# Patch layernorm normalisation moved from the Vector engine to the Scalar engine, with the negated mean-times-rstd bias made on GpSimd

A Trainium2 kernel in raw Bass, reviewed for correctness before it was run.

## The reference

~~~python
import numpy as np
import jax
import jax.numpy as jnp
def _softmax(x, axis=-1):
    return jax.nn.softmax(x, axis=axis)
def _gelu(x):
    return jax.nn.gelu(x, approximate=True)
def _silu(x):
    return jax.nn.silu(x)
def _sigmoid(x):
    return jax.nn.sigmoid(x)
def _layernorm(x, axis=-1, eps=1e-05):
    m = jnp.mean(x, axis=axis, keepdims=True)
    v = jnp.var(x, axis=axis, keepdims=True)
    return (x - m) / jnp.sqrt(v + eps)
def _scatter_add(tgt, idx, src, axis=0):
    return tgt.at[idx].add(src)
def _segment_sum(src, seg, n):
    return jax.ops.segment_sum(src, seg, n)
kernel_name = 'mk_vit_tower_d1_tok_img1024_r4_202159'
def setup_inputs(seed: int=0):
    np.random.seed(seed)
    _w = jnp.asarray
    def _rec_inputs():
        import jax
        import jax.numpy as jnp
        _rk = jax.random.key(seed)
        x = -0.00016672 + 0.999947 * jax.random.normal(jax.random.fold_in(_rk, 1), (64, 3, 96, 96), jnp.float32)
        return x
    x = _rec_inputs()
    def _L0_tok_setup():
        import jax, jax.numpy as jnp
        import numpy as np
        B, C, H, W = (64, 3, 96, 96)
        P = 16
        NP = H // P * (W // P)
        PD = C * P * P
        ED = 256
        NCLS = 1
        def _layernorm(x, g, b, eps=1e-05):
            mu = jnp.mean(x, axis=-1, keepdims=True)
            var = jnp.mean(jnp.square(x - mu), axis=-1, keepdims=True)
            return (x - mu) * jax.lax.rsqrt(var + eps) * g + b
        key = jax.random.key(seed)
        ks = jax.random.split(key, 8)
        x = jax.random.normal(ks[0], (B, C, H, W), dtype=jnp.float32)
        ln1_g = jnp.ones((PD,), jnp.float32)
        ln1_b = jnp.zeros((PD,), jnp.float32)
        W_proj = jax.random.normal(ks[1], (PD, ED), jnp.float32) / np.sqrt(PD)
        b_proj = jnp.zeros((ED,), jnp.float32)
        ln2_g = jnp.ones((ED,), jnp.float32)
        ln2_b = jnp.zeros((ED,), jnp.float32)
        cls_token = jax.random.normal(ks[2], (1, NCLS, ED), jnp.float32)
        pos_emb = jax.random.normal(ks[3], (1, NP + NCLS, ED), jnp.float32)
        return {'x': x, 'ln1_g': ln1_g, 'ln1_b': ln1_b, 'W_proj': W_proj, 'b_proj': b_proj, 'ln2_g': ln2_g, 'ln2_b': ln2_b, 'cls_token': cls_token, 'pos_emb': pos_emb}
    _L0_tok_all = _L0_tok_setup()
    _L0_tok_in = {k: v for k, v in _L0_tok_all.items() if k in ('ln1_g', 'ln1_b', 'W_proj', 'b_proj', 'ln2_g', 'ln2_b', 'cls_token', 'pos_emb')}
    del _L0_tok_all
    def _L0_attn_setup():
        import jax, jax.numpy as jnp
        import numpy as np
        B, L, H = (8, 512, 256)
        MASK_IDENTITY = True
        key = jax.random.key(seed)
        ks = jax.random.split(key, 7)
        s = 1.0 / np.sqrt(H)
        return {'x': jax.random.normal(ks[0], (B, L, H), dtype=jnp.float32), 'Wq': jax.random.uniform(ks[1], (H, H), jnp.float32, -s, s), 'bq': jax.random.uniform(ks[2], (H,), jnp.float32, -s, s), 'Wk': jax.random.uniform(ks[3], (H, H), jnp.float32, -s, s), 'bk': jax.random.uniform(ks[4], (H,), jnp.float32, -s, s), 'Wv': jax.random.uniform(ks[5], (H, H), jnp.float32, -s, s), 'bv': jax.random.uniform(ks[6], (H,), jnp.float32, -s, s)}
    _L0_attn_all = _L0_attn_setup()
    _L0_attn_in = {k: v for k, v in _L0_attn_all.items() if k in ('Wq', 'bq', 'Wk', 'bk', 'Wv', 'bv')}
    del _L0_attn_all
    def _L0_ffn_setup():
        import jax, jax.numpy as jnp
        from jax import lax
        import numpy as np
        B, S, D, H, DO, E, K = (4, 512, 256, 1024, 256, 8, 2)
        CAP_FACTOR = 1.5
        LN_EPS = 1e-05
        key = jax.random.key(seed)
        ks = jax.random.split(key, 8)
        s_in = 1.0 / np.sqrt(D)
        s_h = 1.0 / np.sqrt(H)
        return {'x': jax.random.normal(ks[0], (B, S, D), dtype=jnp.float32), 'router_w': jax.random.normal(ks[1], (D, E), dtype=jnp.float32) * s_in, 'router_b': jnp.zeros((E,), dtype=jnp.float32), 'w1': jax.random.normal(ks[2], (E, D, H), dtype=jnp.float32) * s_in, 'b1': jnp.zeros((E, H), dtype=jnp.float32), 'w2': jax.random.normal(ks[3], (E, H, DO), dtype=jnp.float32) * s_h, 'b2': jnp.zeros((E, DO), dtype=jnp.float32), 'ln_g': jnp.ones((DO,), dtype=jnp.float32), 'ln_b': jnp.zeros((DO,), dtype=jnp.float32)}
    _L0_ffn_all = _L0_ffn_setup()
    _L0_ffn_in = {k: v for k, v in _L0_ffn_all.items() if k in ('router_w', 'router_b', 'w1', 'b1', 'w2', 'b2', 'ln_g', 'ln_b')}
    del _L0_ffn_all
    return {'x': x, 'L0_tok_ln1_g': _L0_tok_in['ln1_g'], 'L0_tok_ln1_b': _L0_tok_in['ln1_b'], 'L0_tok_W_proj': _L0_tok_in['W_proj'], 'L0_tok_b_proj': _L0_tok_in['b_proj'], 'L0_tok_ln2_g': _L0_tok_in['ln2_g'], 'L0_tok_ln2_b': _L0_tok_in['ln2_b'], 'L0_tok_cls_token': _L0_tok_in['cls_token'], 'L0_tok_pos_emb': _L0_tok_in['pos_emb'], 'L0_attn_Wq': _L0_attn_in['Wq'], 'L0_attn_bq': _L0_attn_in['bq'], 'L0_attn_Wk': _L0_attn_in['Wk'], 'L0_attn_bk': _L0_attn_in['bk'], 'L0_attn_Wv': _L0_attn_in['Wv'], 'L0_attn_bv': _L0_attn_in['bv'], 'L0_ffn_router_w': _L0_ffn_in['router_w'], 'L0_ffn_router_b': _L0_ffn_in['router_b'], 'L0_ffn_w1': _L0_ffn_in['w1'], 'L0_ffn_b1': _L0_ffn_in['b1'], 'L0_ffn_w2': _L0_ffn_in['w2'], 'L0_ffn_b2': _L0_ffn_in['b2'], 'L0_ffn_ln_g': _L0_ffn_in['ln_g'], 'L0_ffn_ln_b': _L0_ffn_in['ln_b']}
def reference(x, L0_tok_ln1_g, L0_tok_ln1_b, L0_tok_W_proj, L0_tok_b_proj, L0_tok_ln2_g, L0_tok_ln2_b, L0_tok_cls_token, L0_tok_pos_emb, L0_attn_Wq, L0_attn_bq, L0_attn_Wk, L0_attn_bk, L0_attn_Wv, L0_attn_bv, L0_ffn_router_w, L0_ffn_router_b, L0_ffn_w1, L0_ffn_b1, L0_ffn_w2, L0_ffn_b2, L0_ffn_ln_g, L0_ffn_ln_b):
    import jax
    import jax.numpy as jnp
    def _L0_tok_ref(x, ln1_g, ln1_b, W_proj, b_proj, ln2_g, ln2_b, cls_token, pos_emb):
        import jax, jax.numpy as jnp
        import numpy as np
        B, C, H, W = (64, 3, 96, 96)
        P = 16
        NP = H // P * (W // P)
        PD = C * P * P
        ED = 256
        NCLS = 1
        def _layernorm(x, g, b, eps=1e-05):
            mu = jnp.mean(x, axis=-1, keepdims=True)
            var = jnp.mean(jnp.square(x - mu), axis=-1, keepdims=True)
            return (x - mu) * jax.lax.rsqrt(var + eps) * g + b
        b = x.shape[0]
        h, w = (H // P, W // P)
        patches = x.reshape(b, C, h, P, w, P)
        patches = patches.transpose(0, 2, 4, 3, 5, 1).reshape(b, h * w, P * P * C)
        z = _layernorm(patches, ln1_g, ln1_b)
        z = jnp.einsum('bnp,pe->bne', z, W_proj) + b_proj
        z = _layernorm(z, ln2_g, ln2_b)
        cls = jnp.broadcast_to(cls_token, (b, NCLS, ED))
        z = jnp.concatenate([cls, z], axis=1)
        z = z + pos_emb
        return z
    def _L0_attn_ref(x, Wq, bq, Wk, bk, Wv, bv):
        import jax, jax.numpy as jnp
        import numpy as np
        B, L, H = (8, 512, 256)
        MASK_IDENTITY = True
        q = jnp.einsum('blh,oh->blo', x, Wq) + bq
        k = jnp.einsum('blh,oh->blo', x, Wk) + bk
        v = jnp.einsum('blh,oh->blo', x, Wv) + bv
        hidden = q.shape[-1]
        attn = jnp.einsum('blh,bmh->blm', q / hidden, k)
        if MASK_IDENTITY:
            mask_value = -jnp.finfo(attn.dtype).max
            eye = jnp.eye(attn.shape[-1], dtype=bool)
            attn = jnp.where(eye[None, :, :], mask_value, attn)
        attn = jax.nn.softmax(attn, axis=-1)
        return jnp.einsum('blm,bmh->blh', attn, v)
    def _L0_ffn_ref(x, router_w, router_b, w1, b1, w2, b2, ln_g, ln_b):
        import jax, jax.numpy as jnp
        from jax import lax
        import numpy as np
        B, S, D, H, DO, E, K = (4, 512, 256, 1024, 256, 8, 2)
        CAP_FACTOR = 1.5
        LN_EPS = 1e-05
        Bx, Sx, Dx = x.shape
        N = Bx * Sx
        capacity = max(int(N * CAP_FACTOR / E), K)
        logits = jnp.einsum('bsd,de->bse', x, router_w) + router_b
        probs = jax.nn.softmax(logits, axis=-1)
        topv, topi = lax.top_k(probs, K)
        topv = topv / topv.sum(axis=-1, keepdims=True)
        flat_i = topi.reshape(-1)
        flat_v = topv.reshape(-1)
        mask = flat_i[None, :] == jnp.arange(E)[:, None]
        prio = jnp.where(mask, flat_v[None, :], -1.0)
        pv, pp = lax.top_k(prio, capacity)
        valid = pv > 0.0
        tok = jnp.where(valid, pp // K, 0)
        w = jnp.where(valid, pv, 0.0)
        x_flat = x.reshape(N, Dx)
        xin = x_flat[tok]
        h = jax.nn.gelu(jnp.einsum('ecd,edh->ech', xin, w1) + b1[:, None, :], approximate=False)
        out_e = jnp.einsum('ech,eho->eco', h, w2) + b2[:, None, :]
        out_e = out_e * w[..., None]
        out = jnp.zeros((N, DO), dtype=x.dtype)
        out = out.at[tok.reshape(-1)].add(out_e.reshape(-1, DO))
        out = out.reshape(Bx, Sx, DO)
        mu = out.mean(axis=-1, keepdims=True)
        var = out.var(axis=-1, keepdims=True)
        out = (out - mu) / jnp.sqrt(var + LN_EPS) * ln_g + ln_b
        return out
    h = _L0_tok_ref(x, L0_tok_ln1_g, L0_tok_ln1_b, L0_tok_W_proj, L0_tok_b_proj, L0_tok_ln2_g, L0_tok_ln2_b, L0_tok_cls_token, L0_tok_pos_emb)
    h = h + _L0_attn_ref(_layernorm(h, axis=-1), L0_attn_Wq, L0_attn_bq, L0_attn_Wk, L0_attn_bk, L0_attn_Wv, L0_attn_bv)
    h = h + _L0_ffn_ref(_layernorm(h, axis=-1), L0_ffn_router_w, L0_ffn_router_b, L0_ffn_w1, L0_ffn_b1, L0_ffn_w2, L0_ffn_b2, L0_ffn_ln_g, L0_ffn_ln_b)
    return h
_drawn_inputs = setup_inputs
def setup_inputs(seed=0):
    import zlib
    import numpy as np
    out = dict(_drawn_inputs(seed))
    spreads = {'L0_tok_ln1_g': (1.0, 0.2),
     'L0_tok_ln1_b': (0.0, 0.1),
     'L0_tok_b_proj': (0.0, 0.1),
     'L0_tok_ln2_g': (1.0, 0.2),
     'L0_tok_ln2_b': (0.0, 0.1),
     'L0_ffn_router_b': (0.0, 0.1),
     'L0_ffn_b1': (0.0, 0.1),
     'L0_ffn_b2': (0.0, 0.1),
     'L0_ffn_ln_g': (1.0, 0.2),
     'L0_ffn_ln_b': (0.0, 0.1)}
    factors = {'L0_attn_bq': 24.774, 'L0_attn_bk': 64.0}
    for name, (base, spread) in spreads.items():
        noise = np.random.default_rng([zlib.crc32(name.encode()), seed]).standard_normal(out[name].shape)
        drawn = base * np.exp(spread * noise) if base else spread * noise
        out[name] = jnp.asarray(drawn.astype(out[name].dtype))
    for name, factor in factors.items():
        out[name] = (out[name] * factor).astype(out[name].dtype)
    return out
~~~

## The kernel before

This version passed the check below.

Parts that the change does not touch are left out, as marked.

~~~python
from contextlib import ExitStack
import concourse.bass as bass
from concourse import mybir
fp32 = mybir.dt.float32
fp32r = mybir.dt.float32r
bf16 = mybir.dt.bfloat16
i32 = mybir.dt.int32
u32 = mybir.dt.uint32
u16 = mybir.dt.uint16
ALU = mybir.AluOpType
ACT = mybir.ActivationFunctionType
AX = mybir.AxisListType
EPS = 1e-5
MASKED = -3.0e38
def rep(ap, dim, n):
    shape = list(ap.shape)
    shape[dim] = n
    return ap.broadcast_to(shape)
def vit_tower(nc, x, ln1_g, ln1_b, w_proj, b_proj, ln2_g, ln2_b, cls_token, pos_emb,
              wq_t, bq, wk_t, bk, wv_t, bv, router_w, router_b, w1, b1, w2, b2, ln_g, ln_b, out):
    IMAGES, PATCHES, PD = x.shape
    ED = w_proj.shape[1]
    L = PATCHES + 1
    PER = 128 // L
    P = 112
    TILES = -(-IMAGES // PER)
    LIVE_LAST = (IMAGES - PER * (TILES - 1)) * L
    PC = PD // 128
    EC = ED // 128
    E, _, HID = w1.shape
    HC = HID // 128
    CAP = int(IMAGES * L * 1.5 / E)
    JT = -(-CAP // P)
    SLOTS = JT * P
    COLS = E * JT
    PAD = 24
    Q = 2 * TILES
    HALF = PD // 2
    TRASH = Q * P
    WAYS = 16
    SHIFTS = [12, 8, 4, 0]
    ctx = ExitStack()
    with ctx:
        def sb(name, shape, dt=fp32):
            return ctx.enter_context(nc.sbuf_tensor(name, shape, dt))
        def sem(name):
            return ctx.enter_context(nc.semaphore(name))
        x2_rows = nc.dram_tensor("x2_rows", [TILES * P, ED], fp32, kind="Internal").ap()
        y_rows = nc.dram_tensor("y_rows", [TRASH + COLS * P, ED], fp32, kind="Internal").ap()
# ... lines 50 to 77 left out
        stage = sb("stage", [128, 2 * EC * HID])
        xin = stage[0:P, 0:2 * PD].rearrange("p (s f) -> p s f", s=2)
        xn = stage[0:P, 2 * PD:4 * PD].rearrange("p (s f) -> p s f", s=2)
        w1r = stage[:, 0:EC * HID].rearrange("p (c h) -> p c h", c=EC)
        w2r = stage[:, EC * HID:2 * EC * HID].rearrange("p (k o) -> p k o", k=HC)
# ... lines 83 to 89 left out
        ZT = 14
        FILLS = -(-Q // ZT)
        zero = scratch
        GATES = PAD * P
# ... lines 94 to 100 left out
        xstat = sb("xstat", [P, 2, 6])
        xmv = sb("xmv", [P, 2])
        zstat = sb("zstat", [P, 6])
        zmv = sb("zmv", [P, 2])
        zn = sb("zn", [P, ED])
        hstat = sb("hstat", [P, 6])
        hmv = sb("hmv", [P, 2])
        x1 = sb("x1", [P, 2, ED])
        x1T = sb("x1T", [128, 2, EC * P])
        qkT = sb("qkT", [128, 2 * EC, P])
        v = sb("v", [P, 2, ED])
        masked = sb("masked", [P, P])
        smax = sb("smax", [P, 1])
        nmax = sb("nmax", [P, 1])
        prob = sb("prob", [P, P])
        psumr = sb("psumr", [P, 2])
        rinv = sb("rinv", [P, 1])
        probT = sb("probT", [P, P])
        gstat = sb("gstat", [P, 6])
        gmv = sb("gmv", [P, 2])
        x2 = sb("x2", [P, 2, ED])
        x2T = sb("x2T", [128, EC * P])
        rs = sb("rs", [P, 4, 2])
        H = sb("H", [P, TILES, ED])
        LG = sb("LG", [P, E, TILES])
        erev = sb("erev", [P, E, TILES])
        eqm = sb("eqm", [P, E, TILES])
        oh1 = sb("oh1", [P, E, TILES])
        oh2 = sb("oh2", [P, E, TILES])
        lg2 = sb("lg2", [P, E, TILES])
        m12 = sb("m12", [P, 2, TILES])
        f12 = sb("f12", [P, 2, TILES])
        dl = sb("dl", [P, TILES])
        ed = sb("ed", [P, TILES])
        warm = sb("warm", [P, 1])
        gate = sb("gate", [P, 2, TILES])
        valid = sb("valid", [P, TILES])
        V = sb("V", [P, E, PAD])
        V2 = sb("V2", [P, E, TILES])
        pidx = sb("pidx", [128, 1], i32)
        way = sb("way", [128, 1])
        nextd = sb("nextd", [128, len(SHIFTS)])
        cand = sb("cand", [128, 2 * len(SHIFTS)])
# ... lines 144 to 180 left out
        WS = EC * HID
# ... lines 182 to 189 left out
        wph, wpl = (halves[:, 4 * WS + k * PC * ED:4 * WS + (k + 1) * PC * ED]
                    .rearrange("p (c e) -> p c e", c=PC) for k in range(2))
        gst = sb("gst", [P, 2, JT], u32)
        dst = sb("dst", [P, 2, JT], u32)
        xgh = sb("xgh", [128, EC, SLOTS], fp32r)
        xgl = sb("xgl", [128, EC, SLOTS], fp32r)
        hr = wproj.rearrange("p c e -> p (c e)")[:, 0:2 * SLOTS].rearrange("p (s r) -> p s r", s=2)
        yin = halves[0:P, 0:Q * ED].bitcast(fp32).rearrange("p (q f) -> p q f", q=Q)
        ystat = sb("ystat", [P, 2, 6])
        ymv = sb("ymv", [P, 2, 2])
        yrs = sb("yrs", [P, 2, 2])
        pz = ctx.enter_context(nc.psum_tensor("pz", [128, 2, 512], fp32))
        pall = ctx.enter_context(nc.psum_tensor("pall", [128, 6, 512], fp32))
        def bank(b):
            return pz[:, b, :] if b < 2 else pall[:, b - 2, :]
        def pall_half(a, b, which):
            return pall[:, a:b, 0:4 * P].bitcast(u16).rearrange("p b (r h) -> p b r h", h=2)[:, :, :, which]
        c_w = sem("c_w"); c_g = sem("c_g"); c_a = sem("c_a"); c_l = sem("c_l"); c_pool = sem("c_pool"); c_dve = sem("c_dve"); c_pe = sem("c_pe")
        s_zero = sem("s_zero"); s_xz = sem("s_xz"); s_fill = sem("s_fill")
        x_in = [sem("x_in0"), sem("x_in1")]
        x_st = sem("x_st"); x_mv = sem("x_mv"); x_rs0 = sem("x_rs0"); x_rs = sem("x_rs"); x_n = sem("x_n")
        xT_ps = sem("xT_ps"); xT_sb = sem("xT_sb"); z_ps = sem("z_ps"); xT_lo = sem("xT_lo"); wp_hi = sem("wp_hi"); c_zb = sem("c_zb")
        z_st = sem("z_st"); z_mv = sem("z_mv"); z_rs0 = sem("z_rs0"); z_rs = sem("z_rs"); z_n = sem("z_n")
        h_g = sem("h_g"); h_ok = sem("h_ok")
        h_st = sem("h_st"); h_mv = sem("h_mv"); h_rs0 = sem("h_rs0"); h_rs = sem("h_rs"); x1_ok = sem("x1_ok")
        x1T_ps = sem("x1T_ps"); x1T_sb = sem("x1T_sb"); qk_ps = sem("qk_ps"); v_ps = sem("v_ps")
        qk_sb = sem("qk_sb"); v_sb = sem("v_sb"); s_ps = sem("s_ps"); s_msk = sem("s_msk"); s_nmx = sem("s_nmx")
        p_ok = sem("p_ok"); pT_ps = sem("pT_ps"); pT_sb = sem("pT_sb"); o_ps = sem("o_ps")
        r_inv = sem("r_inv"); g_h = sem("g_h"); g_st = sem("g_st"); g_mv = sem("g_mv")
        g_rs0 = sem("g_rs0"); g_rs = sem("g_rs"); x2_ok = sem("x2_ok")
        x2_out = [sem("x2_out0"), sem("x2_out1")]
        x2T_ps = sem("x2T_ps"); x2T_sb = sem("x2T_sb"); l_ps = sem("l_ps"); l_sb = sem("l_sb")
        d_seq = sem("d_seq")
        r_dl = sem("r_dl"); r_ed = sem("r_ed"); r_V = sem("r_V"); r_VT = sem("r_VT"); r_high = sem("r_high"); r_won = sem("r_won")
        r_n = sem("r_n"); r_pick = sem("r_pick"); r_thr = sem("r_thr"); r_ge = sem("r_ge"); r_pos = sem("r_pos")
        r_lo = sem("r_lo"); r_hi = sem("r_hi"); r_val = sem("r_val"); r_list = sem("r_list"); r_idx = sem("r_idx")
        w1_in = sem("w1_in"); w2_in = sem("w2_in")
        w1_hi = sem("w1_hi"); w1_lo = sem("w1_lo"); w2_hi = sem("w2_hi"); w2_lo = sem("w2_lo")
        i_st = sem("i_st")
        i_dst = sem("i_dst")
        g_in = [[sem(f"g_in{a}_{b}") for b in range(JT)] for a in range(2)]
# ... lines 231 to 244 left out
        turn = {}
        def plain(eng, *waits):
            for w, n in waits:
                need(eng, w, n)
# ... lines 249 to 252 left out
        N_W, N_G, N_A, N_L = 16 * 4, 16 * 4 * PER, 16 * 8, 16 * 4
        SKEW = 5
        STEPS = TILES + SKEW
# ... lines 256 to 278 left out
        def _(sp):
            def load_x(t, par):
                n = min(PER, IMAGES - PER * t) if isinstance(t, int) else PER
                for m in range(PER):
                    if m < n:
                        src = x[PER * t + m] if isinstance(t, int) else \
                            x[bass.ds(t * PER + m, 1)].rearrange("a r f -> (a r) f")
                        sp.dma_start(xin[m * L + 1:(m + 1) * L, par, :], src).then_inc(x_in[par], 16)
            yz = y_rows[0:TRASH, :].rearrange("(p q) f -> p q f", q=Q)
            x2_v = x2_rows.rearrange("(p t) f -> p t f", t=TILES)
# ... lines 289 to 299 left out
            def step(i, par):
                t = i + 2
                if live(t):
                    need(sp, x_n, i + 1)
                    load_x(t, par)
                t = i - 4
# ... lines 306 to 326 left out
            def load_w2(e):
                src = w2[e:e + 1] if isinstance(e, int) else w2[bass.ds(e, 1)]
                sp.dma_start(w2r[:, :, :], src.rearrange("a (k p) o -> p (a k) o", p=128)).then_inc(w2_in, 16)
            sp.wait_ge(x_n, TILES)
            sp.wait_ge(xT_ps, TILES)
            sp.wait_ge(z_ps, TILES)
            load_w1(0)
# ... lines 334 to 343 left out
            PAIRS = TILES // 2
# ... lines 345 to 369 left out
            t = TILES - 2
            sp.wait_ge(o_ok, TILES)
            rows_ = PER * L
            for a, b, k in ((0, 96, 0), (96, rows_, 0), (0, 32, 1), (32, LIVE_LAST, 1)):
                sp.dma_start(out[(t + k) * rows_ + a:(t + k) * rows_ + b, :], yo[a:b, k, :]).then_inc(o_out[0], 16)
            sp.wait_ge(o_out[0], 32 * (PAIRS // 2) + 64)
            sp.wait_ge(o_out[1], 32 * (PAIRS // 2))
            for par in range(2):
                sp.wait_ge(x2_out[par], 16 * (TILES // 2))
                sp.wait_ge(y_out[par], 16 * JT * E // 2)
        @block.scalar
        def _(act):
            def load(done, dst_, src):
                nc.scalar.dma_start(dst_, src).then_inc(done, 16)
            load(c_w, wproj[:, :, :], w_proj.rearrange("(c p) e -> p c e", p=128))
            load(c_w, ln1g[:, :], ln1_g)
            load(c_w, ln1b[:, :], ln1_b)
            load(c_w, bproj[:, :], b_proj)
            act.wait_ge(c_pool, 1)
            nc.scalar.copy(ones2[:, :], onesrow[:, 0:P])
            act.wait_ge(c_w, N_W)
            for c in range(PC):
                a = nc.scalar.activation(wph[:, c, :], wproj[:, c, :], ACT.Copy, scale=ln1g[:, c:c + 1])
            a.then_inc(wp_hi, 1)
            load(c_a, wq[:, :, :], wq_t.rearrange("(c p) o -> p c o", p=128))
            load(c_a, wk[:, :, :], wk_t.rearrange("(c p) o -> p c o", p=128))
            load(c_a, wv[:, :, :], wv_t.rearrange("(c p) o -> p c o", p=128))
            load(c_a, bqk[:, 0:EC], bq)
            load(c_a, bqk[:, EC:2 * EC], bk)
            load(c_a, bvb[:, :], rep(bv, 0, P))
            load(c_a, rw[:, :, :], router_w.rearrange("(c p) e -> p c e", p=128))
            load(c_a, rbb[:, :], rep(router_b, 0, P))
            def step(i, par):
                t = i - 3
                if live(t):
                    need(act, s_nmx, t + 1)
                    need(act, pT_ps, t)
                    need(act, r_inv, t - 1)
                    nc.scalar.activation(prob[:, :], masked[:, :], ACT.Exp, bias=nmax[:, 0:1], scale=1.0 / ED,
                                         accum_out=psumr[:, (par + 1) % 2:(par + 1) % 2 + 1]).then_inc(p_ok, 1)
                t = i
                if live(t):
                    need(act, xT_ps, t + 1)
                    need(act, z_ps, t)
                    nc.scalar.copy(xnTh.rearrange("p (b r) -> p b r", b=2), pz[:, :, 0:3 * P]).then_inc(xT_sb, 1)
                if isinstance(i, int) and i == 2:
                    act.wait_ge(c_a, N_A)
                t = i - 2
                if live(t):
                    need(act, qk_ps, t + 1)
                    need(act, s_ps, t)
                    for c in range(2 * EC):
                        a = nc.scalar.activation(qkT[:, c, :], bank(3)[:, c * P:(c + 1) * P], ACT.Identity,
                                                 bias=bqk[:, c:c + 1])
                    a.then_inc(qk_sb, 1)
                t = i - 3
                if live(t):
                    need(act, pT_ps, t + 1)
                    need(act, o_ps, t)
                    nc.scalar.copy(probT[:, :], bank(5)[0:P, 0:P]).then_inc(pT_sb, 1)
                t = i - 1
                if live(t):
                    need(act, x1T_ps, t + 1)
                    need(act, v_ps, t - 1)
                    nc.scalar.copy(x1T[:, (par + 1) % 2, :], bank(6)[:, 0:EC * P]).then_inc(x1T_sb, 1)
                t = i - 4
                if live(t):
                    need(act, x2T_ps, t + 1)
                    need(act, l_ps, t)
                    nc.scalar.copy(x2T[:, :], bank(4)[:, 0:EC * P]).then_inc(x2T_sb, 1)
            pipeline(act, step, 6, 22)
            act.wait_ge(r_dl, 1)
            nc.scalar.activation(ed[:, :], dl[:, :], ACT.Exp).then_inc(r_ed, 1)
            for k in range(2):
                act.wait_ge(r_VT, k + 1)
                nc.scalar.copy(highh[:, k * GATES // 2:(k + 1) * GATES // 2].rearrange("p (b r) -> p b r", b=3),
                               pall_half(3 * k, 3 * k + 3, 1)).then_inc(r_high, 1)
            act.wait_ge(c_l, N_L)
            def w1_high(e):
                act.wait_ge(w1_in, 16 * e + 16)
                need(act, u_ps, e * HC)
# ... lines 451 to 460 left out
            def gelu(e, k):
# ... lines 462 to 464 left out
                nc.scalar.activation(hr[:, k % 2, :], bank(k % 4)[:, 0:SLOTS], ACT.Gelu,
                                     bias=col(b1t, u)).then_inc(u_sb, 1)
            def expert(e, last=False):
                w2_high(e, 0)
# ... lines 469 to 483 left out
            def first_choice(q, par, k, first=False):
# ... lines 485 to 489 left out
                nc.scalar.activation(ya[:, k, :], tile_of(yin, t * 2), ACT.Copy,
                                     scale=col(wtok[:, 0, :], t)).then_inc(a_ok, 1)
            def scaled(q, k, first=False):
                t = q * 2 + k
                act.wait_ge(c_d, t + 1)
                act.wait_ge(c_rs, q + 1)
                if not first:
                    act.wait_ge(o_ok, t - 1)
                nc.scalar.activation(yu[:, k, :], yd[:, k, :], ACT.Copy, scale=yrs[:, 1, k:k + 1]).then_inc(u_ok, 1)
            for k in range(2):
                first_choice(0, 0, k, True)
# ... lines 501 to 518 left out
        def _(pe):
# ... lines 520 to 526 left out
            def step(i, par):
                odd = (par + 1) % 2
                t = i
                if live(t):
                    need(pe, x_n, t + 1)
                    need(pe, xT_lo, t)
                    for c in range(PC):
                        m = nc.tensor.transpose(bank(c // 3)[:, (c % 3) * P:(c % 3 + 1) * P],
                                                xn[:, par, c * 128:(c + 1) * 128], ident[0:P, 0:P])
                    m.then_inc(xT_ps, 1)
                if isinstance(i, int) and i == 2:
                    pe.wait_ge(c_a, N_A)
# ... lines 539 to 582 left out
                if live(t):
# ... lines 584 to 586 left out
                    need(pe, g_h, t)
                    nc.tensor.matmul(bank(7)[0:P, 0:ED], probT[:, :], v[:, odd, :], start=True, stop=True)\
                        .then_inc(o_ps, 1)
                t = i - 2
# ... lines 591 to 598 left out
                if live(t):
                    need(pe, x1_ok, t + 1)
                    need(pe, x1T_sb, t)
                    for c in range(EC):
                        m = nc.tensor.transpose(bank(6)[:, c * P:(c + 1) * P],
                                                x1[:, odd, c * 128:(c + 1) * 128], ident[0:P, 0:P])
                    m.then_inc(x1T_ps, 1)
                t = i - 4
# ... lines 607 to 687 left out
        def _(dve):
            V_ = nc.vector
            V_.memset(xin[:, :, :], 0.0).then_inc(s_xz, 1)
            V_.memset(g2m[:, :], 0.0)
            V_.memset(posb[:, :], 0.0)
            V_.memset(posadd[:, :], 0.0).then_inc(s_zero, 1)
            V_.memset(V[:, :, :], 0.0)
            dve.wait_ge(c_w, N_W)
            dve.wait_ge(c_pool, 1)
            V_.tensor_copy(ln1bb[:, :, :], rep(ln1b[:, :].rearrange("p (c a) -> p c a", a=1), 2, 2)).then_inc(c_dve, 1)
            def stats_x(t, par):
                three = 48
                if isinstance(t, int):
                    n = sum(min(PER, IMAGES - PER * s) for s in range(par, t + 1, 2))
                    dve.wait_ge(x_in[par], 16 * n)
                else:
                    dve.wait_ge(x_in[par], (t - par + 2) * (three // 2))
                for hlf in range(2):
                    m = V_.bn_stats(xstat[:, hlf, :], xin[:, par, hlf * HALF:(hlf + 1) * HALF])
                m.then_inc(x_st, 1)
                plain(dve, (x_st, t + 1), (x_rs0, t))
                V_.bn_aggr(xmv[:, :], xstat[:, :, :].rearrange("p a b -> p (a b)")).then_inc(x_mv, 1)
            def norm_x(t, par):
                dve.wait_ge(x_rs, t + 1)
                dve.wait_ge(x_mv, t + 1)
                need(dve, xT_ps, t - 1)
                V_.tensor_scalar(xn[:, par, :], xin[:, par, :], xmv[:, 0:1], rs[:, 0, 1:2],
                                 ALU.subtract, ALU.mult).then_inc(x_n, 1)
            stats_x(0, 0)
            norm_x(0, 0)
            dve.wait_ge(wp_hi, 1)
            for c in range(PC):
                V_.scalar_tensor_tensor(wpl[:, c, :], wproj[:, c, :], ln1g[:, c:c + 1], wph[:, c, :].bitcast(fp32),
                                        ALU.mult, ALU.subtract)
            dve.wait_ge(c_pe, 1)
            V_.tensor_copy(zb[:, :], bank(2)[0:2, 0:ED]).then_inc(c_zb, 1)
            dve.wait_ge(c_zb, 1)
            V_.tensor_copy(zbh[:, :], zb[:, :]).then_inc(c_zb, 1)
            dve.wait_ge(c_zb, 2)
            V_.tensor_tensor(zb[:, :], zb[:, :], zbh[:, :].bitcast(fp32), ALU.subtract).then_inc(c_zb, 1)
            V_.tensor_scalar(zbm[:, :], zbh[:, :].bitcast(fp32), ident[0:2, 0:1], None, ALU.mult).then_inc(c_zb, 1)
            dve.wait_ge(c_zb, 4)
            V_.scalar_tensor_tensor(zbias[:, :], zb[:, :], ident[0:2, 1:2], zbm[:, :], ALU.mult, ALU.add)\
                .then_inc(c_dve, 1)
            def step(i, par):
                odd = (par + 1) % 2
                masked_t, z_t, g_t, h_t = i - 3, i - 1, i - 4, i - 1
                if live(masked_t):
                    t = masked_t
                    if isinstance(t, int) and t == 0:
                        dve.wait_ge(c_pool, 2)
                    plain(dve, (s_ps, t + 1), (p_ok, t), (s_nmx, t))
                    V_.tensor_tensor_reduce(masked[:, :], bank(5)[0:P, 0:P], amask[:, :], 1.0, MASKED,
                                            ALU.add, ALU.max, smax[:, 0:1]).then_inc(s_msk, 1)
# ... lines 742 to 748 left out
                if live(z_t):
                    t = z_t
                    need(dve, z_rs, t + 1)
                    need(dve, h_g, t)
                    V_.tensor_scalar(zn[:, :], bank(2)[0:P, 0:ED], zmv[:, 0:1], rs[:, 1, 1:2],
                                     ALU.subtract, ALU.mult).then_inc(z_n, 1)
                if live(g_t):
                    t = g_t
# ... lines 757 to 760 left out
                if live(t):
                    need(dve, xT_sb, t + 1)
                    V_.tensor_tensor(xnTl.rearrange("p (b r) -> p b r", b=2), pz[:, :, 0:3 * P],
                                     xnTh.bitcast(fp32).rearrange("p (b r) -> p b r", b=2),
                                     ALU.subtract).then_inc(xT_lo, 1)
                if live(g_t):
                    t = g_t
                    plain(dve, (g_h, t + 1), (g_mv, t))
                    V_.bn_stats(gstat[:, :], tile_of(H, t)).then_inc(g_st, 1)
                t = i - 2
# ... lines 771 to 776 left out
                if live(g_t):
                    t = g_t
                    plain(dve, (g_st, t + 1), (x2_ok, t))
                    V_.bn_aggr(gmv[:, :], gstat[:, :]).then_inc(g_mv, 1)
                if live(h_t):
                    t = h_t
                    plain(dve, (h_ok, t + 1))
                    V_.bn_stats(hstat[:, :], tile_of(H, t)).then_inc(h_st, 1)
                t = i - 5
# ... lines 786 to 790 left out
                if live(h_t):
                    t = h_t
                    plain(dve, (h_st, t + 1), (x1_ok, t))
                    V_.bn_aggr(hmv[:, :], hstat[:, :]).then_inc(h_mv, 1)
                t = i + 1
                if live(t):
                    stats_x(t, odd)
                t = i - 1
                if live(t):
                    need(dve, h_rs, t + 1)
                    need(dve, x1T_ps, t - 1)
                    V_.tensor_scalar(x1[:, odd, :], tile_of(H, t), hmv[:, 0:1], rs[:, 2, 1:2],
                                     ALU.subtract, ALU.mult).then_inc(x1_ok, 1)
                t = i - 4
                if live(t):
# ... lines 806 to 809 left out
                    else:
                        need(dve, x2_out[par], (t - par) * 8)
                    V_.tensor_scalar(x2[:, par, :], tile_of(H, t), gmv[:, 0:1], rs[:, 3, 1:2],
                                     ALU.subtract, ALU.mult).then_inc(x2_ok, 1)
                if isinstance(i, int) and i == 0:
                    dve.wait_ge(c_g, N_G)
                    V_.tensor_tensor(posb[:, :], posb[:, :], posadd[:, :], ALU.add).then_inc(c_dve, 1)
                if isinstance(i, int) and i == 1:
                    V_.memset(zero[:, :], 0.0).then_inc(s_xz, 1)
                if isinstance(i, int) and i == 6:
                    dve.wait_ge(c_pool, 4)
                    V_.tensor_scalar(thi[:, 0:1], pidx[:, :], WAYS - 1, None, ALU.bitwise_and).then_inc(c_zb, 1)
                    dve.wait_ge(c_zb, 5)
                    V_.tensor_copy(way[:, :], thi[:, 0:1]).then_inc(c_zb, 1)
                    dve.wait_ge(c_zb, 6)
                    for k, sh in enumerate(SHIFTS):
                        unit, nxt = 2.0 ** sh, 2.0 ** SHIFTS[k + 1] if k + 1 < len(SHIFTS) else 0.0
                        V_.tensor_scalar(nextd[:, k:k + 1], way[:, :], nxt - unit, -unit, ALU.mult, ALU.add)
                t = i
                if live(t):
                    need(dve, z_ps, t + 1)
                    need(dve, z_n, t)
                    V_.bn_stats(zstat[:, :], bank(2)[0:P, 0:ED]).then_inc(z_st, 1)
                t = i + 1
                if live(t):
                    norm_x(t, odd)
                t = i
                if live(t):
                    plain(dve, (z_st, t + 1))
                    V_.bn_aggr(zmv[:, :], zstat[:, :]).then_inc(z_mv, 1)
            pipeline(dve, step, 7, 19)
            seq = 0
            def link(inst):
                nonlocal seq
                seq += 1
                inst.then_inc(d_seq, 1)
                dve.wait_ge(d_seq, seq)
            def over_e(a):
                return a.rearrange("p e t -> p t e")
            def per_tile(a):
                return rep(a.rearrange("p (a t) -> p a t", a=1), 1, E)
            dve.wait_ge(l_sb, TILES)
            scores = LG
            for k, oh in enumerate((oh1, oh2)):
                link(V_.tensor_reduce(m12[:, k, :], over_e(scores[:, :, :]), AX.X, ALU.max))
                link(V_.tensor_tensor(eqm[:, :, :], scores[:, :, :], per_tile(m12[:, k, :]), ALU.is_equal))
# ... lines 856 to 858 left out
                if k == 0:
# ... lines 860 to 862 left out
                    scores = lg2
            V_.tensor_tensor(dl[:, :], m12[:, 1, :], m12[:, 0, :], ALU.subtract).then_inc(r_dl, 1)
            dve.wait_ge(r_ed, 1)
            link(V_.tensor_scalar(dl[:, :], ed[:, :], 1.0, None, ALU.add))
# ... lines 867 to 918 left out
            posf = pos[:, :, :, :].rearrange("p s e t -> p (s e t)")
            link(V_.tensor_tensor(posf, tincl[:, :, :].rearrange("p a t -> p (a t)"), bank(3)[0:P, 0:n], ALU.subtract))
            link(V_.tensor_tensor(posf, posf, bank(2)[0:P, 0:n], ALU.add))
            above = rep(tincl[:, 0:E, TILES - 1:TILES], 2, TILES)
# ... lines 923 to 937 left out
            BIG = 1.5 * 2.0 ** 23
# ... lines 939 to 956 left out
            link(V_.scalar_tensor_tensor(drow[:, :], bank(4)[0:P, 0:COLS], float(Q), kch[:, :], ALU.mult, ALU.add))
            link(V_.tensor_scalar(idf[:, :], drow[:, :], float(Q), 0.0, ALU.subtract, ALU.max))
            link(V_.tensor_copy(gidx[:, :], idf[:, :]))
            V_.tensor_scalar(gidx[:, :], gidx[:, :], 1, None, ALU.logical_shift_right).then_inc(r_idx, 1)
            link(V_.scalar_tensor_tensor(drow[:, :], drow[:, :], -float(Q), empty[:, :], ALU.add, ALU.add))
            V_.tensor_copy(didx[:, :], drow[:, :]).then_inc(r_idx, 1)
            def h_split(e, k):
# ... lines 964 to 966 left out
                dve.wait_ge(h_hi, u + 1)
                V_.tensor_tensor(hl[:, k, :], hr[:, k % 2, :], hh[:, k, :].bitcast(fp32), ALU.subtract)\
                    .then_inc(h_lo, 1)
            def x_low(e):
                dve.wait_ge(x_hi, e + 1)
                V_.tensor_tensor(xgl[:, :, :], pall[:, 2:4, 0:SLOTS], xgh[:, :, :].bitcast(fp32), ALU.subtract)\
                    .then_inc(x_lo, 1)
            def w1_low(e):
                dve.wait_ge(w1_hi, e + 1)
                V_.tensor_tensor(w1l[:, :, :], w1r[:, :, :], w1h[:, :, :].bitcast(fp32), ALU.subtract)\
                    .then_inc(w1_lo, 1)
            def take_y(e, par, first, last):
# ... lines 979 to 1002 left out
            def summed(q, par, first=False):
# ... lines 1004 to 1014 left out
                for k in range(2):
                    t = q * 2 + k
                    plain(dve, (c_st, t + 1)) if first else plain(dve, (c_st, t + 1), (c_rs0, q))
                    V_.bn_aggr(ymv[:, k, :], ystat[:, k, :]).then_inc(c_mv, 1)
                for k in range(2):
# ... lines 1020 to 1023 left out
                    V_.scalar_tensor_tensor(yd[:, k, :], yc[:, k, :], ymv[:, k, 0:1], lng[:, :],
                                            ALU.subtract, ALU.mult).then_inc(c_d, 1)
            summed(0, 0, True)
            with dve.Fori(0, (TILES // 2 - 1) // 2) as j:
# ... lines 1028 to 1030 left out
        def _(pool):
            G = nc.gpsimd
# ... lines 1033 to 1041 left out
            link(G.memset(ident[:, :], 0.0))
            G.affine_select(out=ident[:, :], in_=ident[:, :], compare_op=ALU.not_equal, fill=1.0, base=0,
                            pattern=[[-1, 128]], channel_multiplier=1).then_inc(c_pool, 1)
            link(G.memset(amask[:, :], MASKED))
            for m in range(PER):
                lo_, hi_ = m * L, (m + 1) * L
                blk = amask[:, lo_:hi_]
                link(G.memset(blk, 0.0))
                link(G.affine_select(out=blk, in_=blk, compare_op=ALU.is_ge, fill=MASKED, base=-lo_,
                                     pattern=[[0, L]], channel_multiplier=1))
                link(G.affine_select(out=blk, in_=blk, compare_op=ALU.is_ge, fill=MASKED, base=hi_ - 1,
                                     pattern=[[0, L]], channel_multiplier=-1))
            G.affine_select(out=amask[:, :], in_=amask[:, :], compare_op=ALU.not_equal, fill=MASKED, base=0,
                            pattern=[[-1, P]], channel_multiplier=1).then_inc(c_pool, 1)
            pool.wait_ge(c_pool, 2)
            def rstd(slot, mv, ready, n, mid, done):
                plain(pool, (ready, n))
                G.tensor_scalar(rs[:, slot, 0:1], mv[:, 1:2], EPS, None, ALU.add).then_inc(mid, 1)
                need(pool, mid, n)
                G.tensor_tensor(rs[:, slot, 1:2], rs[:, slot, 0:1], neghalf[:, :], ALU.pow).then_inc(done, 1)
            rstd(0, xmv, x_mv, 1, x_rs0, x_rs)
            def masks_table():
                G.memset(onesf[:, :], 1.0)
                link(G.memset(onesb[:, :], 1.0))
                G.affine_select(out=below[:, :], in_=onesb[:, :], compare_op=ALU.is_gt, fill=0.0, base=0,
                                pattern=[[1, 128]], channel_multiplier=-1)
                g3 = grp[:, :].rearrange("p (e w) -> p e w", w=WAYS)
                link(G.affine_select(out=g3, in_=onesb[:, :].rearrange("p (e w) -> p e w", w=WAYS), compare_op=ALU.is_ge,
                                     fill=0.0, base=0, pattern=[[-WAYS, E], [0, WAYS]], channel_multiplier=1))
                link(G.affine_select(out=g3, in_=g3, compare_op=ALU.is_ge, fill=0.0, base=WAYS - 1,
                                     pattern=[[WAYS, E], [0, WAYS]], channel_multiplier=-1))
                G.affine_select(out=pick[:, :], in_=onesf[:, 0:E], compare_op=ALU.is_equal, fill=0.0, base=0,
                                pattern=[[-WAYS, E]], channel_multiplier=1).then_inc(c_pool, 1)
            def live_table():
                link(G.memset(valid[:, :], 1.0))
                G.affine_select(out=valid[:, TILES - 1:TILES], in_=valid[:, TILES - 1:TILES], compare_op=ALU.is_gt,
                                fill=0.0, base=LIVE_LAST, pattern=[[0, 1]], channel_multiplier=-1)
                G.affine_select(out=valid[:, 0:TILES - 1], in_=valid[:, 0:TILES - 1], compare_op=ALU.is_gt,
                                fill=0.0, base=PER * L, pattern=[[0, TILES - 1]], channel_multiplier=-1)
                G.memset(keep0[:, :, :], 1.0)
                link(G.memset(row1[:, :], 0.0))
# ... lines 1083 to 1093 left out
            def step(i, par):
                t = i - 1
                if live(t):
                    need(pool, z_n, t + 1)
                    if isinstance(t, int) and t == 0:
                        pool.wait_ge(c_g, N_G)
                        pool.wait_ge(c_dve, 3)
                    G.tensor_tensor(tile_of(H, t), zn[:, :], g2m[:, :], ALU.mult).then_inc(h_g, 1)
                    plain(pool, (h_g, t + 1))
                    G.tensor_tensor(tile_of(H, t), tile_of(H, t), posb[:, :], ALU.add).then_inc(h_ok, 1)
                t = i - 4
                if live(t):
                    need(pool, x2_ok, t)
                    rstd(3, gmv, g_mv, t + 1, g_rs0, g_rs)
                t = i - 1
                if live(t):
                    need(pool, x1_ok, t)
                    rstd(2, hmv, h_mv, t + 1, h_rs0, h_rs)
                t = i + 1
                if live(t):
                    need(pool, x_n, t)
                    rstd(0, xmv, x_mv, t + 1, x_rs0, x_rs)
                if isinstance(i, int) and 2 <= i < 5:
                    (masks_table, live_table, index_table)[i - 2]()
                t = i
                if live(t):
                    rstd(1, zmv, z_mv, t + 1, z_rs0, z_rs)
            pipeline(pool, step, 7, 21)
            pool.wait_ge(x2_ok, TILES)
            pool.wait_ge(c_l, N_L)
            with pool.Fori(0, TILES) as t:
                G.tensor_tensor(tile_of(H, t), tile_of(H, t), lnb[:, :], ALU.add).then_inc(hb, 1)
            pool.wait_ge(r_hi, 1)
            G.tensor_tensor(ohval[:, :, 1, :], ohhi[:, :, :], rep(qidx[:, :].rearrange("p (q a) -> p q a", a=1), 2, COLS),
                            ALU.mult).then_inc(r_val, 1)
            pool.wait_ge(r_idx, 1)
            for par in range(2):
                pool.wait_ge(x2_out[par], 16 * (TILES // 2))
            pool.wait_ge(s_fill, 16 * FILLS)
            def icol(buf, e):
                return buf[:, e * JT:(e + 1) * JT] if isinstance(e, int) else buf[:, bass.ds(e * JT, JT)]
            def gather(e, par):
                need(pool, gT_ps, e - 1)
                G.tensor_copy(gst[:, par, :], icol(gidx, e)).then_inc(i_st, 1)
                plain(pool, (i_st, e + 1))
                for j in range(JT):
                    pool.indirect_dma_start(
                        xg[:, par, j, :], None, x2_rows,
                        bass.IndirectOffsetOnAxis(ap=gst[:, par, j:j + 1], axis=0)).then_inc(g_in[par][j], 16)
            def w2_low(e):
                for half in range(2):
                    pool.wait_ge(w2_hi, e * 2 + half + 1)
                    k = half * HC // 2
                    G.tensor_tensor(w2l[:, k:k + HC // 2, :], w2r[:, k:k + HC // 2, :],
                                    w2h[:, k:k + HC // 2, :].bitcast(fp32), ALU.subtract).then_inc(w2_lo, 1)
            def scatter(e, par):
                for j in range(JT):
                    plain(pool, (y_sb, e * JT + j + 1))
                    if j == 0:
                        G.tensor_copy(dst[:, par, :], icol(didx, e)).then_inc(i_dst, 1)
                        plain(pool, (i_dst, e + 1))
                    pool.indirect_dma_start(
                        y_rows, bass.IndirectOffsetOnAxis(ap=dst[:, par, j:j + 1], axis=0),
# ... lines 1157 to 1175 left out
            def finish(q, par, first=False):
                if first:
                    plain(pool, (c_mv, q * 2 + 2))
                else:
                    plain(pool, (c_mv, q * 2 + 2), (u_ok, q * 2))
                G.tensor_scalar(yrs[:, 0, :], ymv[:, :, 1], EPS, None, ALU.add).then_inc(c_rs0, 1)
                pool.wait_ge(c_rs0, q + 1)
# ... lines 1183 to 1185 left out
                for k in range(2):
                    t = q * 2 + k
                    plain(pool, (u_ok, t + 1))
                    G.tensor_tensor(yo[:, 2 * par + k, :], yu[:, k, :], tile_of(H, t), ALU.add).then_inc(o_ok, 1)
            finish(0, 0, True)
# ... lines 1191 to 1195 left out
def kernel(**inputs):
# ... lines 1197 to 1200 left out
    B, C, S, _ = a["x"].shape
    ED = a["L0_tok_W_proj"].shape[1]
    n = round((a["L0_tok_pos_emb"].shape[1] - 1) ** 0.5)
    p = S // n
    E, D, HID = a["L0_ffn_w1"].shape
# ... lines 1206 to 1222 left out
    ins = [nc.dram_tensor(k, v_.shape, mybir.dt.from_np(v_.dtype), kind="ExternalInput").ap()
           for k, v_ in arrays.items()]
    out = nc.dram_tensor("out", (B * (n * n + 1), ED), fp32, kind="ExternalOutput").ap()
# ... lines 1226 to 1229 left out
~~~

## The change

The change takes the 768-wide normalisation of each patch tile off the busy Vector engine. GpSimd, which already computes rstd, now also computes -mean·rstd into a third column of `rs` and signals `x_nb`. The Scalar engine then applies `x·rstd + bias` in one Identity activation and raises `x_n`, one tile ahead of the step it runs in. The Vector engine keeps only the statistics, and its reuse of `xmv` is now guarded by `x_nb`.

~~~diff
--- before.py
+++ after.py
@@ -119,9 +119,9 @@
         gstat = sb("gstat", [P, 6])
         gmv = sb("gmv", [P, 2])
         x2 = sb("x2", [P, 2, ED])
         x2T = sb("x2T", [128, EC * P])
-        rs = sb("rs", [P, 4, 2])
+        rs = sb("rs", [P, 4, 3])
         H = sb("H", [P, TILES, ED])
         LG = sb("LG", [P, E, TILES])
         erev = sb("erev", [P, E, TILES])
         eqm = sb("eqm", [P, E, TILES])
@@ -206,9 +206,9 @@
             return pall[:, a:b, 0:4 * P].bitcast(u16).rearrange("p b (r h) -> p b r h", h=2)[:, :, :, which]
         c_w = sem("c_w"); c_g = sem("c_g"); c_a = sem("c_a"); c_l = sem("c_l"); c_pool = sem("c_pool"); c_dve = sem("c_dve"); c_pe = sem("c_pe")
         s_zero = sem("s_zero"); s_xz = sem("s_xz"); s_fill = sem("s_fill")
         x_in = [sem("x_in0"), sem("x_in1")]
-        x_st = sem("x_st"); x_mv = sem("x_mv"); x_rs0 = sem("x_rs0"); x_rs = sem("x_rs"); x_n = sem("x_n")
+        x_st = sem("x_st"); x_mv = sem("x_mv"); x_rs0 = sem("x_rs0"); x_rs = sem("x_rs"); x_nb = sem("x_nb"); x_n = sem("x_n")
         xT_ps = sem("xT_ps"); xT_sb = sem("xT_sb"); z_ps = sem("z_ps"); xT_lo = sem("xT_lo"); wp_hi = sem("wp_hi"); c_zb = sem("c_zb")
         z_st = sem("z_st"); z_mv = sem("z_mv"); z_rs0 = sem("z_rs0"); z_rs = sem("z_rs"); z_n = sem("z_n")
         h_g = sem("h_g"); h_ok = sem("h_ok")
         h_st = sem("h_st"); h_mv = sem("h_mv"); h_rs0 = sem("h_rs0"); h_rs = sem("h_rs"); x1_ok = sem("x1_ok")
@@ -386,8 +386,13 @@
             load(c_w, ln1b[:, :], ln1_b)
             load(c_w, bproj[:, :], b_proj)
             act.wait_ge(c_pool, 1)
             nc.scalar.copy(ones2[:, :], onesrow[:, 0:P])
+            def norm_x(t, par):
+                need(act, x_nb, t + 1)
+                need(act, xT_ps, t - 1)
+                nc.scalar.activation(xn[:, par, :], xin[:, par, :], ACT.Identity, bias=rs[:, 0, 2:3],
+                                     scale=rs[:, 0, 1:2]).then_inc(x_n, 1)
             act.wait_ge(c_w, N_W)
             for c in range(PC):
                 a = nc.scalar.activation(wph[:, c, :], wproj[:, c, :], ACT.Copy, scale=ln1g[:, c:c + 1])
             a.then_inc(wp_hi, 1)
@@ -398,8 +403,9 @@
             load(c_a, bqk[:, EC:2 * EC], bk)
             load(c_a, bvb[:, :], rep(bv, 0, P))
             load(c_a, rw[:, :, :], router_w.rearrange("(c p) e -> p c e", p=128))
             load(c_a, rbb[:, :], rep(router_b, 0, P))
+            norm_x(0, 0)
             def step(i, par):
                 t = i - 3
                 if live(t):
                     need(act, s_nmx, t + 1)
@@ -426,8 +432,11 @@
                 if live(t):
                     need(act, pT_ps, t + 1)
                     need(act, o_ps, t)
                     nc.scalar.copy(probT[:, :], bank(5)[0:P, 0:P]).then_inc(pT_sb, 1)
+                t = i + 1
+                if live(t):
+                    norm_x(t, (par + 1) % 2)
                 t = i - 1
                 if live(t):
                     need(act, x1T_ps, t + 1)
                     need(act, v_ps, t - 1)
@@ -704,18 +713,11 @@
                     dve.wait_ge(x_in[par], (t - par + 2) * (three // 2))
                 for hlf in range(2):
                     m = V_.bn_stats(xstat[:, hlf, :], xin[:, par, hlf * HALF:(hlf + 1) * HALF])
                 m.then_inc(x_st, 1)
-                plain(dve, (x_st, t + 1), (x_rs0, t))
+                plain(dve, (x_st, t + 1), (x_nb, t))
                 V_.bn_aggr(xmv[:, :], xstat[:, :, :].rearrange("p a b -> p (a b)")).then_inc(x_mv, 1)
-            def norm_x(t, par):
-                dve.wait_ge(x_rs, t + 1)
-                dve.wait_ge(x_mv, t + 1)
-                need(dve, xT_ps, t - 1)
-                V_.tensor_scalar(xn[:, par, :], xin[:, par, :], xmv[:, 0:1], rs[:, 0, 1:2],
-                                 ALU.subtract, ALU.mult).then_inc(x_n, 1)
             stats_x(0, 0)
-            norm_x(0, 0)
             dve.wait_ge(wp_hi, 1)
             for c in range(PC):
                 V_.scalar_tensor_tensor(wpl[:, c, :], wproj[:, c, :], ln1g[:, c:c + 1], wph[:, c, :].bitcast(fp32),
                                         ALU.mult, ALU.subtract)
@@ -829,11 +831,8 @@
                 if live(t):
                     need(dve, z_ps, t + 1)
                     need(dve, z_n, t)
                     V_.bn_stats(zstat[:, :], bank(2)[0:P, 0:ED]).then_inc(z_st, 1)
-                t = i + 1
-                if live(t):
-                    norm_x(t, odd)
                 t = i
                 if live(t):
                     plain(dve, (z_st, t + 1))
                     V_.bn_aggr(zmv[:, :], zstat[:, :]).then_inc(z_mv, 1)
@@ -1058,9 +1057,13 @@
                 plain(pool, (ready, n))
                 G.tensor_scalar(rs[:, slot, 0:1], mv[:, 1:2], EPS, None, ALU.add).then_inc(mid, 1)
                 need(pool, mid, n)
                 G.tensor_tensor(rs[:, slot, 1:2], rs[:, slot, 0:1], neghalf[:, :], ALU.pow).then_inc(done, 1)
-            rstd(0, xmv, x_mv, 1, x_rs0, x_rs)
+            def scale_x(t):
+                rstd(0, xmv, x_mv, t + 1, x_rs0, x_rs)
+                plain(pool, (x_rs, t + 1))
+                G.tensor_scalar(rs[:, 0, 2:3], xmv[:, 0:1], rs[:, 0, 1:2], -1.0, ALU.mult, ALU.mult).then_inc(x_nb, 1)
+            scale_x(0)
             def masks_table():
                 G.memset(onesf[:, :], 1.0)
                 link(G.memset(onesb[:, :], 1.0))
                 G.affine_select(out=below[:, :], in_=onesb[:, :], compare_op=ALU.is_gt, fill=0.0, base=0,
@@ -1111,9 +1114,9 @@
                     rstd(2, hmv, h_mv, t + 1, h_rs0, h_rs)
                 t = i + 1
                 if live(t):
                     need(pool, x_n, t)
-                    rstd(0, xmv, x_mv, t + 1, x_rs0, x_rs)
+                    scale_x(t)
                 if isinstance(i, int) and 2 <= i < 5:
                     (masks_table, live_table, index_table)[i - 2]()
                 t = i
                 if live(t):
~~~

## The check

The check is the build for the chip, then a run in the instruction-level simulator with its race detector on. The run must end, and the outputs must be finite and agree with the reference within bounds. The ways it can end:

A. it passes
B. a data race: two accesses to the same memory (SBUF, PSUM or DRAM) that nothing orders, a PSUM bank conflict among them
C. a semaphore race: a wait that different increments can meet, or an increment or clear that is not ordered with a wait and can change what the wait sees
D. deadlock or hang: instructions wait on each other for ever, whether the build finds the cycle, the simulator stops, or the run times out
E. NaN or inf turns up in an output or on the way
F. wrong values: finite, but they differ from the reference by more than the check allows
G. a read of memory that was never written or still holds another tile's data, or an access out of bounds
H. the build refuses the kernel: no space, an operand or instruction that the hardware rules do not allow, or a check of the builder such as low-precision accumulation
I. the chip stops the program with an error

## The review, before the run

Sizes: IMAGES is 64, L is 37 and PER is 3, so TILES = 22 (tiles 0 to 21) and STEPS = 27.

**`xmv`.** DVE writes it in `bn_aggr`. Only GpSimd reads it now, for the variance and then for the mean. The new guard `plain(dve, (x_st, t + 1), (x_nb, t))` makes DVE wait for the last GpSimd read of the previous tile. Safe.

**`rs[:, 0, 1:3]`.** GpSimd writes it and ACT reads it. `need(act, x_nb, t + 1)` orders the read after the write. `need(pool, x_n, t)` before `scale_x(t)` orders the next write after the read. Inside `scale_x`, `plain(pool, (x_rs, t + 1))` covers the read of rstd. Safe.

**`xstat`.** The removed DVE `norm_x` waited on `x_mv`, which also kept the next `bn_stats` off `xstat` while `bn_aggr` read it. The order survives transitively. DVE waits `need(dve, xT_sb, t + 1)` earlier in the same step. That wait follows the transposes, `x_n`, `x_nb` and `x_mv` of the previous tile. The line that sets `t` there is not shown, but the `z_ps` wait of the step requires `t = i`. Safe.

**`xin` and `xn`.** SP reloads `xin` after `need(sp, x_n, i + 1)`, which now means ACT has read it; DVE's statistics come before that through `x_mv`. ACT's read follows the DMA through DVE's `x_in` wait. `xn` is rewritten after `need(act, xT_ps, t - 1)`. The later reuse of `stage` by w1 waits for `x_n` and `xT_ps` at TILES. Safe.

**Order within a step.** ACT at step i waits for `x_nb >= i + 2`, so for DVE's `stats_x(i + 1)` in step i. In the visible code, DVE needs only the `xT_sb` copy and attention copies that ACT issues before `norm_x`. GpSimd needs `x_n >= i + 1`, raised in ACT's step i-1. No cycle appears here. The prologue is also sound: `scale_x(0)` needs only `stats_x(0)`.

**Numerics and shapes.** Scale and bias are [112, 1] fp32 columns, and x·rstd − mean·rstd is harmless for inputs near unit variance. Zero rows give rstd near 316 and a zero bias, which is finite.

**Trip counts: the place that deserves least trust.** Each engine unrolls its head and tail and loops over the middle through `pipeline(eng, step, lo, hi)`. The helper's body is not shown, but its arguments fit pairs of steps over [lo, hi). The spans 16, 12 and 14 are all even, as the static `par` requires.

GpSimd already has a `t = i + 1` stage and uses `pipeline(pool, step, 7, 21)`. Its last looped step is 20, so its last tile is 21. DVE stops at 19, because the last tile has one image and its dynamic `x_in` count assumes three.

ACT keeps `pipeline(act, step, 6, 22)`. That suited its old stages, the furthest ahead of which was `t = i`, with last looped step 21 and tile 21.

The new ACT stage is `t = i + 1`. In the loop `t` is a register expression, and the code elsewhere treats such a tile as always live (`isinstance(t, int)`). `live(t)` is a Python test and cannot drop one trip. At step 21 ACT therefore executes `norm_x(22, ...)`, which waits for `x_nb >= 23`.

GpSimd raises `x_nb` once in `scale_x(0)` and once for each of tiles 1 to 21, which is 22 in total. No other increment exists. ACT then never reaches the `x1T` copy of tile 20 or the `x2T` copy of tile 17, so PE, DVE, GpSimd and SP stall behind it. Ending the ACT loop at 21 from an odd start, as GpSimd does, would remove the extra trip.

The remaining doubt is the hidden bodies of `pipeline` and `live`. An inclusive bound would make GpSimd's old loop overrun as well, and that version passed.

Chances: A 6%, B 4%, C 1%, D 86%, E 0.5%, F 1%, G 0.5%, H 1%, I 0%.

Forecast: D

## The result

The version deadlocked.

~~~text
DeadlockException: Deadlock detected!
simulate(): machine quiescent with 7 timeline(s) still parked — deadlock:
  core 0 I-1367: parked on SemWait { wait: SyncWait { sync_type: semaphore, id: 137, ant_name: Some("x1T_sb"), wait_mode: sem_ge_imm, wait_value: Some(21), wait_reg: None }, receive_overhead_ns: 12 }
  core 0 I-201: parked on SemWait { wait: SyncWait { sync_type: semaphore, id: 155, ant_name: Some("x2_ok"), wait_mode: sem_ge_imm, wait_value: Some(19), wait_reg: None }, receive_overhead_ns: 0 }
  core 0 I-3364: parked on SemWait { wait: SyncWait { sync_type: semaphore, id: 139, ant_name: Some("v_ps"), wait_mode: sem_ge_imm, wait_value: Some(21), wait_reg: None }, receive_overhead_ns: 11 }
  core 0 I-4549: parked on SemWait { wait: SyncWait { sync_type: semaphore, id: 152, ant_name: Some("g_mv"), wait_mode: sem_ge_imm, wait_value: Some(19), wait_reg: None }, receive_overhead_ns: 35 }
  core 0 I-4551: parked on DeviceAcquire { device: Engine { engine: Pool, component: WAIT_STAGE }, role: OTHER, parts: DeviceParts { mask: 65535, mode: 0 } }
  core 0 I-4553: parked on DeviceAcquire { device: Engine { engine: Pool, component: WAIT_STAGE }, role: OTHER, parts: DeviceParts { mask: 65535, mode: 0 } }
  core 0 I-518: parked on SemWait { wait: SyncWait { sync_type: semaphore, id: 116, ant_name: Some("x_nb"), wait_mode: sem_ge_reg, wait_value: None, wait_reg: Some("Activation_tmp_515") }, receive_overhead_ns: 4 }
  The program has branches, so an instruction said to be still to come may never run.
  Core 0: ACT is stuck at I-518 (EventSemaphore, just before kernel.py:393): x_nb (Sem116) is 22 and must be >= 23. Everything found on this core that adds to it has run; PL I-4517 (TensorScalarPtr, kernel.py:1064) is the last in program order.
  Core 0: PL is stuck at I-4549 (TensorScalarPtr, kernel.py:1058): g_mv (Sem152) is 18 and must be >= 19. DVE I-3368 (BNStatsAggregate, kernel.py:782) would add 1, but comes 3 instructions after I-3364, where DVE is stuck; 3 more instructions would add to it.
  Core 0: PE is stuck at I-1367 (EventSemaphore, just before kernel.py:556): x1T_sb (Sem137) is 20 and must be >= 21. ACT I-495 (TensorCopy, kernel.py:443) adds 1 on each pass of its loop, and ACT is stuck in that loop at I-518; 2 more instructions would add to it.
  Core 0: DVE is stuck at I-3364 (EventSemaphore, just before kernel.py:778): v_ps (Sem139) is 20 and must be >= 21. PE I-1379 (Matmult, kernel.py:563) would add 1, but comes 11 instructions after I-1367, where PE is stuck; 1 more instruction would add to it.
[cut]
~~~

## The repair

A later version passed the same check. Against the failing version:

~~~diff
--- before.py
+++ after.py
@@ -440,19 +440,19 @@
                 if live(t):
                     need(act, x1T_ps, t + 1)
                     need(act, v_ps, t - 1)
                     nc.scalar.copy(x1T[:, (par + 1) % 2, :], bank(6)[:, 0:EC * P]).then_inc(x1T_sb, 1)
                 t = i - 4
                 if live(t):
                     need(act, x2T_ps, t + 1)
                     need(act, l_ps, t)
                     nc.scalar.copy(x2T[:, :], bank(4)[:, 0:EC * P]).then_inc(x2T_sb, 1)
-            pipeline(act, step, 6, 22)
+            pipeline(act, step, 6, 20)
             act.wait_ge(r_dl, 1)
             nc.scalar.activation(ed[:, :], dl[:, :], ACT.Exp).then_inc(r_ed, 1)
             for k in range(2):
                 act.wait_ge(r_VT, k + 1)
                 nc.scalar.copy(highh[:, k * GATES // 2:(k + 1) * GATES // 2].rearrange("p (b r) -> p b r", b=3),
                                pall_half(3 * k, 3 * k + 3, 1)).then_inc(r_high, 1)
             act.wait_ge(c_l, N_L)
             def w1_high(e):
                 act.wait_ge(w1_in, 16 * e + 16)
~~~

## Why

**The fault.** The change adds a stage to the Scalar engine's step but leaves that step's loop bound alone:

- added: `t = i + 1`, then `if live(t):` and `norm_x(t, (par + 1) % 2)`
- unchanged: `pipeline(act, step, 6, 22)`

Before the change, the stage furthest ahead in this step was `t = i`. With 64 images, three per tile, there are 22 tiles, numbered 0 to 21. A loop over steps 6 to 21 ended with `t = i` at tile 21, so the bound 22 was right.

The new stage runs one tile further. At step 21 it asks for tile 22, which does not exist. Inside the loop `t` is a register expression, so the build cannot drop this one trip. `norm_x` then executes `need(act, x_nb, t + 1)`, a wait for 23.

GpSimd raises `x_nb` once in `scale_x(0)` and once for each of tiles 1 to 21, which is 22 in total. The tool reports exactly this: `x_nb (Sem116) is 22 and must be >= 23`. It adds that `Everything found on this core that adds to it has run`. The root is therefore a wait that no increment can meet, not a cycle. The `sem_ge_reg` wait mode and `ACT is stuck in that loop` place the wait in the loop. The value 23 gives `t` = 22 and `i` = 21, the second half of the last pair.

**The other parked engines.** In ACT's step, `norm_x` comes before the `x1T` copy (`t = i - 1`).

- At step 21 that copy would serve tile 20. It is never reached, so `x1T_sb` stays at 20.
- PE waits at I-1367 for `x1T_sb` to reach 21. Its I-1379, which adds to `v_ps`, comes 11 instructions later.
- DVE waits at I-3364 for `v_ps` to reach 21. Its I-3368, which adds to `g_mv`, comes three instructions later.
- GpSimd waits at I-4549 for `g_mv` to reach 19. I-4551 and I-4553 are parked on Pool's `WAIT_STAGE`.
- I-201 waits for `x2_ok` to reach 19. DVE raises `x2_ok` later in its step than the `gmv` aggregate. The printed part of the message does not name I-201's engine.

All of these lead back to ACT. PE, DVE and GpSimd are victims.

**The repair.** It is one line: `pipeline(act, step, 6, 20)`. The last looped step is then 19, whose new stage handles tile 20. Step 20 is outside the loop with a Python integer `i`, so its new stage handles tile 21. At step 21 `t` is the integer 22, which `live(t)` can reject while the kernel is being written.

This cures the fault. The surplus wait is no longer emitted, no real wait is weakened, and all 22 tiles are still normalised. The span 6 to 20 stays even, as the fixed `par` of a pair needs; 21 with the same start would not.

The failing version's other edits are untouched by the repair: the third column of `rs`, the `x_nb` semaphore, `scale_x`, the new guard on `xmv` and the activation itself. They passed the check as written.

**Not settled.** The bodies of `pipeline` and `live` are left out above. The half-open bounds are inferred from the call arguments and from the pass of the version before the change, whose ACT and GpSimd loops an inclusive end would have carried to tile 22. The value 23 and the pass with the end at 20 agree with them but would also fit an inclusive end.

## On a chip

The fault would hang a chip too, since nothing in the code ever raises `x_nb` to 23 and ACT would wait for ever, so this is not only a checker's objection. The Trainium skill, "Debugging Trainium Hangs", lists unsatisfiable semaphore waits among the causes of a kernel hang and describes the execute timeout that follows; no run on a chip is shown.

## The review in hindsight

The review named the cause and the letter. The deciding step was to compare the end of each engine's loop with its furthest-ahead stage. GpSimd, with a `t = i + 1` stage, stops at 21; ACT, newly given such a stage, kept 22. From there the count was short: `norm_x(22, ...)` needs `x_nb >= 23`, and only 22 increments exist. The tool printed the same two numbers.

The predicted stall also held. The review said ACT would not reach the `x1T` copy of tile 20, and PE was parked with `x1T_sb` at 20, needing 21.

It closed its main doubt well. `pipeline` is left out above, so an inclusive end bound had to be excluded, and the passing GpSimd loop excluded it.

The fix it suggested, an end of 21 from an odd start, is not the one that ran. The repair kept the start at 6 and ended at 20. The suggested form is not run.

## What to carry to other kernels

When a stage moves from one engine's software pipeline to another's, recompute the loop end on the receiving engine. The last looped step plus the largest look-ahead must not pass the last tile. A guard tested in Python can trim an unrolled step but cannot drop a single trip of a runtime loop. Compare the largest value waited for with the total number of increments, and if the steps run in pairs, check that the span from start to end stays even.
